# A change to a kernel

A Trainium2 kernel in raw Bass. Each change is traced through the code before it is run; then its result is given, and at the end why.

## The inputs

From the reference program:

~~~python
kernel_name = 'mk_lm_tower_d1_tok_ids256_r4_1cde92'
~~~

The reference program's inputs, by name, type and shape:

~~~text
x: int32 [64, 128]
L0_tok_freq_bands: float32 [32]
L0_tok_w1: float32 [64, 128]
L0_tok_b1: float32 [128]
L0_tok_gamma: float32 [128]
L0_tok_beta: float32 [128]
L0_tok_w2: float32 [128, 64]
L0_tok_b2: float32 [64]
L0_attn_in_proj_w: float32 [644, 64]
L0_attn_conv_w: float32 [384, 1, 4]
L0_attn_conv_b: float32 [384]
L0_attn_dt_bias: float32 [4]
L0_attn_A_log: float32 [4]
L0_attn_D: float32 [4]
L0_attn_norm_w: float32 [256]
L0_attn_out_proj_w: float32 [64, 256]
L0_ffn_Wg: float32 [8, 64]
L0_ffn_bg: float32 [8]
L0_ffn_W1: float32 [8, 256, 64]
L0_ffn_b1: float32 [8, 256]
L0_ffn_W2: float32 [8, 64, 256]
L0_ffn_b2: float32 [8, 64]
~~~

## The kernel

This version passes the check below. Parts that the changes do not touch are left out, as marked.

~~~python
from contextlib import ExitStack
import numpy as np
import concourse.bass as bass
from concourse import mybir
F32 = mybir.dt.float32
F16 = mybir.dt.float16
I32 = mybir.dt.int32
U32 = mybir.dt.uint32
ALU = mybir.AluOpType
ACT = mybir.ActivationFunctionType
AX = mybir.AxisListType
NSEQ, T = 64, 128
D, HID = 64, 128
NF = 32
DI, NH, HD, NS, KW = 256, 4, 64, 64, 4
NXBC = DI + 2 * NS
NIN = DI + NXBC + NH
E, EH = 8, 256
GB = 4
NG = NSEQ // GB
GT = GB * T
NK = 3 * NF + 1
PAD = 3
SW = PAD + T + 1
NQ = 2 * E
LN_EPS = 1e-5
WSCALE = 256.0
MASKED = -1e30
NCH = 4
NP = E // 2
def constants():
# ... lines 32 to 36 left out
    dft[:, 0] = np.tile(cos, (1, 3))
    dft[:, 1] = np.tile(-sin, (1, 3))
# ... lines 39 to 45 left out
    return {
# ... lines 47 to 51 left out
        "iota": np.tile(np.arange(E, dtype=np.float32), (128, 1)),
    }
def build(nc, inp, out):
    with ExitStack() as ctx:
        def sb(name, shape, dt=F32):
            return ctx.enter_context(nc.sbuf_tensor(name, shape, dt))
        def sem(name):
            return ctx.enter_context(nc.semaphore(name))
        bank = [ctx.enter_context(nc.psum_tensor(f"bank{i}", [128, 512], F32)) for i in range(8)]
# ... lines 61 to 89 left out
        bg = sb("bg", [128, E])
        ew1_hi = sb("ew1_hi", [128, E * EH], F16)
        ew1_lo = sb("ew1_lo", [128, E * EH], F16)
        eb1 = sb("eb1", [128, NQ])
        ew2 = sb("ew2", [128, NQ, D])
# ... lines 95 to 106 left out
        coef = sb("coef", [NK, NSEQ])
        h = sb("h", [128, NG, GB, 2, D])
        ut_parts = sb("ut_parts", [128, NSEQ, SW], F16)
        ut_pair = sb("ut_pair", [128, NSEQ, SW], F16)
# ... lines 111 to 125 left out
        cs_dram = nc.dram_tensor("cs_dram", [NSEQ * NH, T], F32).ap()
        csb = sb("csb", [128, GB * NH, T])
        dec = sb("dec", [128, GB, NH, T])
# ... lines 129 to 156 left out
        share_dram = nc.dram_tensor("share_dram", [E, GT], F32).ap()
# ... lines 158 to 161 left out
        res = sb("res", [128, GB, D])
        ew1 = dec[:, :, :, :].rearrange("p b h t -> p (b h t)")
        csb_flat = csb[:, :, :].rearrange("p a t -> p (a t)")
        win = csb_flat[:, 0:NIN]
# ... lines 166 to 173 left out
        mixer_loaded = sem("mixer_loaded")
        bigloaded = sem("bigloaded")
        poolset = sem("poolset")
        utset = sem("utset")
# ... lines 178 to 181 left out
        mix_weights = sem("mix_weights")
        scaled = sem("scaled")
        expert_weights = sem("expert_weights")
        spec_ps = sem("spec_ps")
        m2_ready = sem("m2_ready")
# ... lines 187 to 218 left out
        csb_loaded = sem("csb_loaded")
# ... lines 220 to 289 left out
        big_loads = [
# ... lines 291 to 298 left out
            (bg[:, :], inp["bg"].partition_broadcast(128)),
            (ew1[0:D, :], inp["ew1T"]), (ew1[D:128, :], inp["ew1T"]),
            (eb1[:, :], inp["eb1"].rearrange("e (j p) -> p (e j)", j=2)),
            (ew2[:, :, :], inp["ew2T"].rearrange("(q p) d -> p q d", p=128)),
            (eb2[:, :], inp["eb2"].rearrange("(p e) d -> (e d) p", e=2)),
        ]
        NIDS, NTOKEN, NMIXER, NBIG = len(ids_loads), len(token_loads), len(mixer_loads), len(big_loads)
        DVE_TURNS = [1, 3, 5, 7, 9]
        def half(q):
            return 2 * (2 * (q // 4) + q % 2) + (q % 4) // 2
        def hid_done(q, f):
            on_act = [t for t in range(NQ) if t not in DVE_TURNS]
            done, turns = (hid_dve, DVE_TURNS) if q in DVE_TURNS else (hid_act, on_act)
            return done, len(turns) * f + (turns.index(q) + 1)
        def live(g):
            return not isinstance(g, int) or 0 <= g < NG
        def at(k, n):
            return isinstance(k, int) and k == n
        def after(g, n):
            return not isinstance(g, int) or g >= n
        def stretch(eng, step, lead, unroll, end, steps, extra={}):
            def written_out(k):
                step(k, k % unroll)
                if k in extra:
                    extra[k]()
            for k in range(lead):
                written_out(k)
            with eng.Fori(0, (end - lead) // unroll) as i:
                for s in range(unroll):
                    step(i * unroll + (lead + s), (lead + s) % unroll)
            for k in range(end, steps):
                written_out(k)
        def half_cols(a):
            return slice(a * NSEQ * NH // 2, (a + 1) * NSEQ * NH // 2)
        def down_bank(k, p):
            return bank[p if p >= 2 and at(k, NG + 1) else 6 + p % 2]
        T_LEAD, T_END, T_STEPS = 6, 12, NG + 5
        L_LEAD, L_STEPS = 4, NG + 3
        @block.sync
        def _(sp_):
            for dst, src in ids_loads:
                sp_.dma_start(dst, src, allow_slow_non_contiguous=True).then_inc(ids_loaded, 16)
            for dst, src in token_loads:
                sp_.dma_start(dst, src, allow_slow_non_contiguous=True).then_inc(token_loaded, 16)
            for dst, src in mixer_loads:
                sp_.dma_start(dst, src, allow_slow_non_contiguous=True).then_inc(mixer_loaded, 16)
            sp_.wait_ge(bias_zeroed, 1)
            sp_.dma_start(bias_row[D - 1:D, :], inp["convb"].rearrange("(a c) -> a c", a=1)) \
               .then_inc(bias_loaded, 16)
            def save_sums(a):
                sp_.wait_ge(csT_ready, a + 1)
                sp_.dma_start(cs_dram[a * 128:(a + 1) * 128, :], csT[:, a, :]).then_inc(cs_saved, 16)
                sp_.wait_ge(cs_saved, 16 * (a + 1))
            save_sums(0)
            def step(k, slot):
                m, f, r = k, k - 2, k - 4
                if at(k, 3):
                    save_sums(1)
                if live(m):
                    if after(m, 1):
                        sp_.wait_ge(exponent_ready, m * GB)
                    sp_.dma_start(csb[:, :, :], cs_dram[bass.ts(m, GB * NH), :].partition_broadcast(128)) \
                       .then_inc(csb_loaded, 16)
                if live(r):
                    sp_.wait_ge(res_ready, r + 1)
                    sp_.dma_start(out[bass.ts(r, GB)].rearrange("b t d -> t b d"), res[:, :, :]) \
                       .then_inc(stored, 16)
                if live(f):
                    sp_.wait_ge(combT_ready, f + 1)
                    if after(f, 1):
                        sp_.wait_ge(share_loaded, 32 * f)
                    sp_.dma_start(share_dram, combT[:, :]).then_inc(share_saved, 16)
                    if after(f, 1):
                        sp_.wait_ge(prod_ready, NP * f)
                    sp_.wait_ge(share_saved, 16 * f + 16)
                    for e in range(2):
                        sp_.dma_start(share[e * D:(e + 1) * D, :, :],
                                      share_dram.rearrange("(p e) t -> e p t", e=2)[e].partition_broadcast(D)) \
                           .then_inc(share_loaded, 16)
            stretch(sp_, step, L_LEAD, 1, NG, L_STEPS + 1)
            sp_.wait_ge(stored, 16 * NG)
        @block.gpsimd
        def _(pool):
            pool.memset(mhalf_w[:, :], -0.5).then_inc(poolc, 1)
            pool.memset(coef[:, :], 1.0).then_inc(poolset, 1)
            pool.memset(mhalf[:, :], -0.5).then_inc(poolc, 1)
            pool.memset(wz_lo[:, :], 0.0).then_inc(poolset, 1)
            pool.memset(bias_row[:, :], 0.0).then_inc(bias_zeroed, 1)
            pool.memset(ut_parts[:, :, 0:PAD], 0.0).then_inc(utset, 1)
            pool.memset(ut_pair[:, :, 0:PAD + 1], 0.0).then_inc(utset, 1)
            pool.memset(udup[:, :, :, :, D - 1:D], 1.0).then_inc(const_rows, 1)
            pool.wait_ge(m2_ready, 1)
            pool.wait_ge(poolc, 2)
            def inverse(c):
                cols = bass.ts(c, NSEQ // NCH)
                pool.tensor_tensor(inv[:, cols], m2[:, cols], mhalf_w[:, cols], ALU.pow).then_inc(inv_ready, 1)
            inverse(0)
            def step(k, slot):
                w, f, c = k, k - 1, k - 3
                ws, fs, cs_ = slot, (slot - 1) % 2, (slot - 1) % 2
                if live(w):
                    if isinstance(w, int):
                        pool.wait_ge(coef_ready, w // (NG // NCH) + 1)
                    if after(w, 2):
                        pool.wait_ge(h_ps, w - 1)
                    pool.tensor_tensor(wsc[:, ws], w1c[:, None, :].to_broadcast([NK, GB, HID]),
                                       coef[:, bass.ts(w, GB), None].to_broadcast([NK, GB, HID]),
                                       ALU.mult).then_inc(wsc_ready, 1)
                if isinstance(k, int) and k < NCH - 1:
                    inverse(k + 1)
                if live(c):
                    pool.wait_ge(h1_ready, c + 1)
                    if after(c, 2):
                        pool.wait_ge(ssq2_ready, c - 1)
                    pool.tensor_tensor(csq[:, cs_], h[:, c, :, 1, :], h[:, c, :, 1, :], ALU.mult) \
                        .then_inc(csq_ready, 1)
                if live(f):
                    pool.wait_ge(var1_ready, f + 1)
                    if after(f, 2):
                        pool.wait_ge(hn_ready, f - 1)
                    pool.tensor_tensor(rstd1[:, fs], var1[:, fs], mhalf[:, :], ALU.pow).then_inc(rstd1_ready, 1)
                if live(c):
                    pool.wait_ge(var2_ready, c + 1)
                    if after(c, 2):
                        pool.wait_ge(u_ready, c - 1)
                    pool.tensor_tensor(rstd2[:, cs_], var2[:, cs_], mhalf[:, :], ALU.pow).then_inc(rstd2_ready, 1)
                if at(k, 3):
                    pool.wait_ge(bigloaded, 16 * NBIG)
                    pool.tensor_tensor(dskip_eye[:, :, :], ident[:, None, :].to_broadcast([128, NH, T]),
                                       dskip[:, :, None].to_broadcast([128, NH, T]), ALU.mult).then_inc(skip_ready, 1)
                    pool.memset(ones[:, :], 1.0).then_inc(poolset, 1)
                    pool.memset(euler[:, :], float(np.e)).then_inc(poolc, 1)
                    pool.wait_ge(scaled, 2)
                    pool.tensor_tensor(ew1_lo[:, :], ew1[:, :], ew1_hi[:, :], ALU.subtract) \
                        .then_inc(expert_weights, 1)
            stretch(pool, step, T_LEAD, 2, T_END, T_STEPS)
            def lstep(k, slot):
                m, o, f, r = k, k - 1, k - 2, k - 3
                def skip(b):
                    if live(m):
                        pool.wait_ge(mix_ready, GB * m + (b + 1))
                        pool.tensor_tensor(dec[:, b], dec[:, b], dskip_eye[:, :, :], ALU.add).then_inc(skip_ready, 1)
                def add_pair(p):
                    if live(f) and not at(k, NG + 1):
                        pool.wait_ge(prod_ready, NP * f + (p + 1))
                        if p > 1:
                            pool.wait_ge(acc_sum, (NP - 1) * f + (p - 1))
                        pool.tensor_tensor(prod[:, 0, :], prod[:, 0, :], prod[:, p, :], ALU.add) \
                            .then_inc(acc_sum, 1)
                if live(r) and not at(k, L_STEPS - 1):
                    pool.wait_ge(prod_ready, NP * r + NP)
                    pool.wait_ge(acc_sum, (NP - 1) * r + (NP - 2))
                    if after(r, 1):
                        pool.wait_ge(out_ps, r)
                    pool.tensor_tensor(acc[:, :], prod[:, 0, :], prod[:, NP - 1, :], ALU.add).then_inc(acc_sum, 1)
                if live(f):
                    pool.wait_ge(gap_ready, f + 1)
                    pool.tensor_tensor(egap[:, :], euler[:, :], gap[:, :], ALU.pow).then_inc(egap_ready, 1)
                if live(o):
                    pool.wait_ge(ysq_ready, o + 1)
                    if after(o, 1):
                        pool.wait_ge(yssq_ps, o)
                    pool.tensor_tensor(ysum[:, :], ysq[:, 0, :], ysq[:, 1, :], ALU.add).then_inc(ysum_ready, 1)
                if live(o):
                    pool.wait_ge(yvar_ready, o + 1)
                    pool.tensor_tensor(yrstd[:, :], yvar[:, :], mhalf[:, :], ALU.pow).then_inc(yrstd_ready, 1)
                skip(0)
                skip(1)
                skip(2)
                if live(o):
                    pool.wait_ge(h2_ready, o + 1)
                    pool.tensor_tensor(hsq2[:, :, :], h[:, o, :, 1, :], h[:, o, :, 1, :], ALU.mult) \
                        .then_inc(hsq2_ready, 1)
                skip(3)
                if live(o):
                    pool.wait_ge(var3_ready, o + 1)
                    pool.tensor_tensor(rstd3[:, :], var3[:, :], mhalf[:, :], ALU.pow).then_inc(rstd3_ready, 1)
                add_pair(1)
                add_pair(2)
            stretch(pool, lstep, L_LEAD, 1, NG, L_STEPS)
        @block.scalar
        def _(act):
            for dst, src in big_loads:
                act.dma_start(dst, src, allow_slow_non_contiguous=True).then_inc(bigloaded, 16)
            act.wait_ge(token_loaded, 16 * NTOKEN)
            def step(k, slot):
                f, b, d = k - 1, k - 2, k - 4
                fs, bs = (slot - 1) % 2, slot
                if live(f):
                    act.wait_ge(h_ps, f + 1)
                    if after(f, 2):
                        act.wait_ge(var1_ready, f - 1)
                    for j in range(GB):
                        ins = act.activation(hsq[:, fs, j, :], bank[fs][:, j * T:(j + 1) * T], ACT.Square,
                                             accum_out=ssq1[:, fs, j:j + 1])
                    ins.then_inc(ssq1_ready, 1)
                if live(b):
                    act.wait_ge(hnT_ps, b + 1)
                    if after(b, 2):
                        act.wait_ge(h1_ps, b - 1)
                    act.activation(gel[:, bs, :], bank[2 + bs][:, :], ACT.Gelu, bias=beta[:, :],
                                   scale=gamma[:, :]).then_inc(gel_ready, 1)
                if live(d):
                    act.wait_ge(uT_ps, d + 1)
                    act.wait_ge(utset, 2)
                    uT = bank[5][:, :].rearrange("p (b t) -> p b t", b=GB)
                    act.activation(ut_pair[D:128, bass.ts(d, GB), PAD + 1:PAD + T + 1], uT[D:128], ACT.Copy) \
                       .then_inc(uhi_ready, 1)
                    act.activation(ut_parts[0:D, bass.ts(d, GB), PAD:PAD + T], uT[0:D], ACT.Copy) \
                       .then_inc(uhi_ready, 1)
                if live(d):
                    act.wait_ge(uhi_ready, 2 * d + 2)
                    act.activation(ut_pair[0:D, bass.ts(d, GB), PAD:PAD + T],
                                   ut_parts[0:D, bass.ts(d, GB), PAD:PAD + T], ACT.Copy).then_inc(pair_ready, 1)
                if at(k, 2):
                    act.wait_ge(bigloaded, 16 * NBIG)
                    act.activation(ew1[:, :], ew1[:, :], ACT.Copy, scale=WSCALE).then_inc(scaled, 1)
                    act.wait_ge(scaled, 1)
                    act.activation(ew1_hi[:, :], ew1[:, :], ACT.Copy).then_inc(scaled, 1)
            def soft_exp(a):
                if a == 0:
                    act.activation(aneg[:, :], aneg[:, :], ACT.Exp).then_inc(aexp, 1)
                act.wait_ge(sp_dve, 3 * a + 1)
                act.activation(sp[1][:, half_cols(a)], sp[1][:, half_cols(a)], ACT.Exp).then_inc(sp_act, 1)
            def soft_ln(a):
                act.wait_ge(sp_dve, 3 * a + 2)
                act.activation(sp[0][:, half_cols(a)], sp[2][:, half_cols(a)], ACT.Ln).then_inc(sp_act, 1)
            stretch(act, step, T_LEAD, 2, T_END, T_STEPS, {13: lambda: soft_exp(0), 14: lambda: soft_ln(0)})
            def lstep(k, slot):
                m, o, f = k, k - 1, k - 2
                def relu(q):
                    if live(f):
                        act.wait_ge(hid_ps, NQ * f + (q + 1))
                        if q >= 4 or after(f, 1):
                            act.wait_ge(down_done, NQ * f + (q - 3))
                        act.activation(hid[:, q % 4, :], bank[4 + q % 2][:, :], ACT.Relu,
                                       bias=eb1[:, half(q):half(q) + 1]) \
                           .then_inc(hid_act, 1)
                def silu_x(i):
                    if i == 0 and after(m, 2):
                        act.wait_ge(y_ps, 2 * m - 2)
                    act.wait_ge(x_ps, 2 * m + (i + 1))
                    act.activation(xs[:, slot, 2 * i:2 * i + 2].rearrange("p b h d -> p (b h d)"), bank[2 * i][:, :],
                                   ACT.Silu, scale=1.0 / WSCALE).then_inc(xs_ready, 1)
                def silu_z(i):
                    act.wait_ge(z_ps, 2 * m + (i + 1))
                    if i == 0 and after(m, 1):
                        act.wait_ge(yg_ready, 2 * m)
                    act.activation(zs[:, i, :], bank[3 - i][:, :], ACT.Silu, scale=1.0 / WSCALE) \
                       .then_inc(zs_ready, 1)
                def decay(b):
                    if live(m):
                        act.wait_ge(exponent_ready, GB * m + (b + 1))
                        act.activation(dec[:, b], dec[:, b], ACT.Exp).then_inc(decay_ready, 1)
                if live(m):
                    silu_x(0)
                if live(m):
                    silu_z(0)
                    silu_x(1)
                if live(o):
                    act.wait_ge(yg_ready, 2 * o + 2)
                    if after(o, 1):
                        act.wait_ge(ysum_ready, o)
                    act.activation(ysq[:, :, :], yg[:, :, :], ACT.Square).then_inc(ysq_ready, 1)
                relu(0)
                if live(m):
                    act.wait_ge(bc_ps, m + 1)
                    if after(m, 1):
                        act.wait_ge(g_ps, m)
                    act.activation(bT[:, :], bank[0][0:NS, :], ACT.Silu,
                                   scale=1.0 / WSCALE).then_inc(bc_ready, 1)
                    act.activation(cT[:, :], bank[0][NS:128, :], ACT.Silu,
                                   scale=1.0 / WSCALE).then_inc(bc_ready, 1)
                relu(2)
                if live(f):
                    act.wait_ge(combT_ps, f + 1)
                    if after(f, 1):
                        act.wait_ge(share_saved, 16 * f)
                    act.activation(combT[:, :], bank[1][0:E, :], ACT.Copy).then_inc(combT_ready, 1)
                relu(4)
                if live(m):
                    silu_z(1)
                relu(6)
                for b in range(GB):
                    decay(b)
                if at(k, 0):
                    soft_exp(1)
                    soft_ln(1)
                relu(8)
                relu(10)
                relu(11)
                relu(12)
                relu(13)
                relu(14)
                relu(15)
            stretch(act, lstep, L_LEAD, 2, NG, L_STEPS)
        @block.vector
        def _(dve):
            count = [0]
            def link(ins):
                count[0] += 1
                ins.then_inc(dvec, 1)
                dve.wait_ge(dvec, count[0])
            dve.wait_ge(ids_loaded, 16 * NIDS)
            dve.tensor_copy(idsf[:, :], ids[:, :]).then_inc(ids_ready, 1)
            link(dve.tensor_reduce(rowsum[0:NK, 0:1], w1x[:, :], AX.X, ALU.add))
# ... lines 605 to 616 left out
            def coefficients(c):
                cols = bass.ts(c, NSEQ // NCH)
                dve.wait_ge(inv_ready, c + 1)
                link(dve.tensor_tensor(im2[0:NF, cols], m2[0:NF, cols], zero[0:NF, cols], ALU.subtract))
                link(dve.scalar_tensor_tensor(coef[0:NF, cols], im2[0:NF, cols], freq[:, :], inv[0:NF, cols],
                                              ALU.mult, ALU.mult))
                link(dve.tensor_tensor(coef[NF:2 * NF, cols], im[NF:2 * NF, cols], inv[NF:2 * NF, cols], ALU.mult))
                link(dve.tensor_tensor(re[2 * NF:, cols], re[2 * NF:, cols], inv[2 * NF:, cols], ALU.mult))
                dve.tensor_tensor(coef[2 * NF:3 * NF, cols], re[2 * NF:, cols], zero[2 * NF:, cols], ALU.add) \
                   .then_inc(coef_ready, 1)
# ... lines 627 to 634 left out
            def input_weights():
                dve.wait_ge(mixer_loaded, 16 * NMIXER)
                link(dve.tensor_tensor(win[:, :], win[:, :], wlast[:, :], ALU.subtract))
                link(dve.tensor_scalar(win[:, :], win[:, :], WSCALE, None, ALU.mult))
                dve.wait_ge(poolset, 2)
                for d0, s0, n in ((0, 0, DI), (DI, DI + NXBC, NH)):
                    link(dve.tensor_copy(wz_hi[:, d0:d0 + n], win[:, s0:s0 + n]))
                    link(dve.tensor_tensor(wz_lo[0:D, d0:d0 + n], win[0:D, s0:s0 + n], wz_hi[0:D, d0:d0 + n],
                                           ALU.subtract))
                dve.sem_inc(dt_weights, 1)
            def conv_weights(j):
                tap = taps[:, KW - 1 - j, :]
                link(dve.tensor_tensor(tap, win[:, DI:DI + NXBC], tap, ALU.mult))
                if j == 0:
                    dve.wait_ge(bias_loaded, 16)
                    link(dve.scalar_tensor_tensor(tap, bias_row[:, :], WSCALE, tap, ALU.mult, ALU.add))
                link(dve.tensor_copy(wc_hi[:, j, :], tap))
                rows = slice(0, D) if j % 2 == 0 else slice(D, 128)
                link(dve.tensor_tensor(wc_lo[rows, j // 2, :], tap[rows], wc_hi[rows, j, :], ALU.subtract))
                dve.sem_inc(mix_weights, 1)
            def late_weights():
                dve.wait_ge(bigloaded, 16 * NBIG)
                for a in range(2):
                    link(dve.tensor_scalar(wo[:, a, 0, :], wo[:, a, 0, :], normw[:, a:a + 1], None, ALU.mult))
                    link(dve.tensor_reduce(rowsum[:, 0:1], wo[:, a, 0, :], AX.X, ALU.add))
                    link(dve.tensor_scalar(rowsum[:, 1:2], rowsum[:, 0:1], -1.0 / D, None, ALU.mult))
                    link(dve.tensor_scalar(wo[:, a, 1, :], wo[:, a, 0, :], rowsum[:, 1:2], None, ALU.add))
                link(dve.tensor_scalar(wg[:, :], wg[:, :], WSCALE, None, ALU.mult))
                link(dve.tensor_copy(wg_hi[:, :], wg[:, :]))
                link(dve.tensor_tensor(wg_lo[:, :], wg[:, :], wg_hi[:, :], ALU.subtract))
                link(dve.tensor_scalar(eb1[:, :], eb1[:, :], WSCALE, None, ALU.mult))
                link(dve.tensor_scalar(ew2[:, :, :], ew2[:, :, :], 1.0 / WSCALE, None, ALU.mult))
                dve.sem_inc(expert_weights, 1)
            def step(k, slot):
                f, b, c, d, e = k - 1, k - 2, k - 3, k - 4, k - 5
                fs, bs, cs_, ds_ = (slot - 1) % 2, slot, (slot - 1) % 2, slot
                if live(b):
                    dve.wait_ge(rstd1_ready, b + 1)
                    if after(b, 2):
                        dve.wait_ge(hnT_ps, b - 1)
                    dve.tensor_tensor(hn[:, bs], bank[bs][:, :].rearrange("p (b c) -> p b c", b=GB),
                                      rstd1[:, bs, :, None].to_broadcast([128, GB, HID]),
                                      ALU.mult).then_inc(hn_ready, 1)
                if live(c):
                    dve.wait_ge(h1_ps, c + 1)
                    dve.tensor_tensor(h[:, c], bank[4][:, :].rearrange("p (b i d) -> p b i d", b=GB, i=2),
                                      b2x[:, None, :, :].to_broadcast([128, GB, 2, D]), ALU.add) \
                       .then_inc(h1_ready, 1)
                if live(d):
                    dve.wait_ge(rstd2_ready, d + 1)
                    if after(d, 2):
                        dve.wait_ge(uT_ps, d - 1)
                    dve.tensor_tensor(udup[:, ds_, :, :, 0:D - 1],
                                      h[:, d, :, 1, None, 0:D - 1].to_broadcast([128, GB, 2, D - 1]),
                                      rstd2[:, ds_, :, None, None].to_broadcast([128, GB, 2, D - 1]),
                                      ALU.mult).then_inc(u_ready, 1)
                if live(f):
                    dve.wait_ge(ssq1_ready, f + 1)
                    dve.tensor_scalar(var1[:, fs], ssq1[:, fs], 1.0 / HID, LN_EPS, ALU.mult, ALU.add) \
                       .then_inc(var1_ready, 1)
                if live(c):
                    dve.wait_ge(csq_ready, c + 1)
                    dve.tensor_reduce(ssq2[:, cs_], csq[:, cs_], AX.X, ALU.add).then_inc(ssq2_ready, 1)
                    dve.wait_ge(ssq2_ready, c + 1)
                    dve.tensor_scalar(var2[:, cs_], ssq2[:, cs_], 1.0 / D, LN_EPS, ALU.mult, ALU.add) \
                       .then_inc(var2_ready, 1)
                if live(e):
                    dve.wait_ge(dt_ps, e + 1)
                    dve.tensor_scalar(dt[:, bass.ts(e, GB * NH)], bank[6][:, 0:GB * NH], 1.0 / WSCALE, None,
                                      ALU.mult).then_inc(dt_copied, 1)
                if live(d):
                    uT = bank[5][:, :].rearrange("p (b t) -> p b t", b=GB)
                    dve.wait_ge(uhi_ready, 2 * d + 1)
                    dve.tensor_tensor(ut_parts[D:128, bass.ts(d, GB), PAD:PAD + T], uT[D:128],
                                      ut_pair[D:128, bass.ts(d, GB), PAD + 1:PAD + T + 1], ALU.subtract) \
                       .then_inc(ulo_ready, 1)
                if isinstance(k, int) and k < NCH - 1:
                    coefficients(k + 1)
                if at(k, 1):
                    input_weights()
                if isinstance(k, int) and 2 <= k < 2 + KW:
                    conv_weights(k - 2)
            def soft_start(a):
                dve.wait_ge(dt_copied, NG // 2 * (a + 1))
                v = dt[:, half_cols(a)].rearrange("p (b h) -> p b h", h=NH)
                link(dve.tensor_tensor(v, v, dtbias[:, None, :].to_broadcast([128, NSEQ // 2, NH]), ALU.add))
                dve.scalar_tensor_tensor(sp[1][:, half_cols(a)], dt[:, half_cols(a)], -1.0, dt[:, half_cols(a)],
                                         ALU.mult, ALU.min).then_inc(sp_dve, 1)
            def soft_middle(a):
                dve.wait_ge(sp_act, 2 * a + 1)
                dve.tensor_scalar(sp[2][:, half_cols(a)], sp[1][:, half_cols(a)], 1.0, None, ALU.add) \
                   .then_inc(sp_dve, 1)
                if a == 0:
                    dve.wait_ge(aexp, 1)
                    link(dve.tensor_scalar(aneg[:, :], aneg[:, :], -1.0, None, ALU.mult))
            def soft_end(a):
                dve.wait_ge(sp_act, 2 * a + 2)
                lnw, e_, w = (t[:, half_cols(a)] for t in sp)
                one = csT[:, a, :]
                link(dve.tensor_scalar(one, w, 1.0, None, ALU.is_equal))
                link(dve.tensor_tensor(lnw, lnw, one, ALU.add))
                link(dve.tensor_tensor(lnw, lnw, e_, ALU.mult))
                link(dve.scalar_tensor_tensor(w, w, -1.0, one, ALU.add, ALU.add))
                link(dve.reciprocal(e_, w))
            def soft_last(a):
                lnw, e_, w = (t[:, half_cols(a)] for t in sp)
                link(dve.tensor_tensor(lnw, lnw, e_, ALU.mult))
                link(dve.scalar_tensor_tensor(dt[:, half_cols(a)], dt[:, half_cols(a)], 0.0, lnw, ALU.max, ALU.add))
                link(dve.tensor_tensor(e_.rearrange("p (b h) -> p b h", h=NH),
                                       dt[:, half_cols(a)].rearrange("p (b h) -> p b h", h=NH),
                                       aneg[:, None, :].to_broadcast([128, NSEQ // 2, NH]), ALU.mult))
                dve.sem_inc(sp_dve, 1)
            def take_sums(a):
                dve.wait_ge(cs_ps, a + 1)
                dve.tensor_copy(cs[:, half_cols(a)], bank[7][:, 0:128]).then_inc(cs_ready, 1)
            def take_transposed(a):
                dve.wait_ge(csT_ps, a + 1)
                dve.tensor_copy(csT[:, a, :], bank[7][:, 128:256]).then_inc(csT_ready, 1)
            stretch(dve, step, T_LEAD, 2, T_END, T_STEPS,
                    {12: lambda: soft_start(0), 14: lambda: soft_middle(0), 15: lambda: soft_end(0),
                     16: lambda: soft_last(0), 17: lambda: take_sums(0), 18: lambda: take_transposed(0)})
            soft_start(1)
            late_weights()
            def lstep(k, slot):
                m, o, f, r = k, k - 1, k - 2, k - 3
                def relu(q):
                    if live(f):
                        dve.wait_ge(hid_ps, NQ * f + (q + 1))
                        if q >= 4 or after(f, 1):
                            dve.wait_ge(down_done, NQ * f + (q - 3))
                        dve.tensor_scalar(hid[:, q % 4, :], bank[4 + q % 2][:, :], eb1[:, half(q):half(q) + 1], 0.0,
                                          ALU.add, ALU.max).then_inc(hid_dve, 1)
                def weigh(p, f):
                    if live(f):
                        dve.wait_ge(down_done, NQ * f + (4 * p + 4))
                        if p == 0 and after(f, 1):
                            dve.wait_ge(acc_sum, (NP - 1) * f)
                        dve.wait_ge(share_loaded, 32 * f + 32)
                        dve.scalar_tensor_tensor(prod[:, p, :], down_bank(f + 2, p)[:, :], eb2[:, p:p + 1],
                                                 share[:, p, :], ALU.add, ALU.mult).then_inc(prod_ready, 1)
                def exponents(b):
                    if live(m):
                        if b == 0:
                            dve.wait_ge(csb_loaded, 16 * m + 16)
                            if after(m, 1):
                                dve.wait_ge(y_ps, 2 * m)
                        for i in range(NH):
                            col = (b * NH + i)
                            ins = dve.scalar_tensor_tensor(dec[:, b, i, :], csb[:, col, :],
                                                           cs[:, bass.ds(m * (GB * NH) + col, 1)], mask[:, :],
                                                           ALU.subtract, ALU.min)
                        ins.then_inc(exponent_ready, 1)
                def mix(b):
                    if live(m):
                        if b == 0:
                            dve.wait_ge(g_ps, m + 1)
                        dve.wait_ge(decay_ready, GB * m + (b + 1))
                        for i in range(NH):
                            ins = dve.scalar_tensor_tensor(dec[:, b, i, :], dec[:, b, i, :],
                                                           dt[:, bass.ds(m * (GB * NH) + (b * NH + i), 1)],
                                                           bank[1][:, b * T:(b + 1) * T], ALU.mult, ALU.mult)
                        ins.then_inc(mix_ready, 1)
                def gate_y(i):
                    if live(m):
                        dve.wait_ge(y_ps, 2 * m + (i + 1))
                        dve.wait_ge(zs_ready, 2 * m + 2)
                        if i == 0 and after(m, 1):
                            dve.wait_ge(o_ps, m)
                        dve.tensor_tensor(yg[:, i, :], bank[2 + i][:, :], zs[:, i, :], ALU.mult) \
                           .then_inc(yg_ready, 1)
                if live(f):
                    dve.wait_ge(u2T_ps, f + 1)
                    if after(f, 1):
                        dve.wait_ge(hid_ps, NQ * f)
                    dve.tensor_copy(u2T[:, :], bank[1][:, :]).then_inc(u2hi_ready, 1)
                    dve.wait_ge(u2hi_ready, f + 1)
                    dve.tensor_tensor(u2T[D:128, :], bank[1][D:128, :], u2T[D:128, :], ALU.subtract) \
                       .then_inc(u2lo_ready, 1)
                weigh(3, r)
                if live(f):
                    dve.wait_ge(s_ps, f + 1)
                    dve.scalar_tensor_tensor(score[:, :, :], bank[1][:, 0:GB * E].rearrange("p (b e) -> p b e", b=GB),
                                             1.0 / WSCALE, bg[:, None, :].to_broadcast([128, GB, E]),
                                             ALU.mult, ALU.add).then_inc(gate, 1)
                    dve.wait_ge(gate, 7 * f + 1)
                exponents(0)
                if live(f):
                    for b in range(GB):
                        ins = dve.max(top[:, b, :], score[:, b, :])
                    ins.then_inc(gate, 1)
                    dve.wait_ge(gate, 7 * f + 2)
                    if after(f, 1):
                        dve.wait_ge(egap_ready, f)
                    dve.tensor_tensor(gap[:, :], top[:, :, 1], top[:, :, 0], ALU.subtract).then_inc(gap_ready, 1)
                    for b in range(GB):
                        ins = dve.max_index(topi[:, b, :], top[:, b, :], score[:, b, :])
                    ins.then_inc(gate, 1)
                relu(1)
                if live(f):
                    dve.wait_ge(gate, 7 * f + 3)
                    dve.tensor_copy(topf[:, :, :], topi[:, :, 0:2]).then_inc(gate, 1)
                    dve.wait_ge(egap_ready, f + 1)
                    dve.tensor_scalar(gsum[:, :], egap[:, :], 1.0, None, ALU.add).then_inc(gate_sum, 1)
                    dve.wait_ge(gate_sum, 2 * f + 1)
                    dve.reciprocal(prob[:, 0, :], gsum[:, :]).then_inc(gate_sum, 1)
                    dve.wait_ge(gate_sum, 2 * f + 2)
                    dve.tensor_tensor(prob[:, 1, :], egap[:, :], prob[:, 0, :], ALU.mult).then_inc(gate, 1)
                    dve.wait_ge(gate, 7 * f + 4)
                    for i in range(2):
                        ins = dve.tensor_tensor(pick[:, i], iota[:, None, :].to_broadcast([128, GB, E]),
                                                topf[:, :, i, None].to_broadcast([128, GB, E]), ALU.is_equal)
                    ins.then_inc(gate, 1)
                    dve.wait_ge(gate, 7 * f + 6)
                    ins = dve.tensor_tensor(pick[:, :], pick[:, :],
                                            prob[:, :, :, None].to_broadcast([128, 2, GB, E]), ALU.mult)
                    ins.then_inc(gate_mul, 1)
                    dve.wait_ge(gate_mul, f + 1)
                    if after(f, 1):
                        dve.wait_ge(combT_ps, f)
                    dve.tensor_tensor(comb[:, :, :], pick[:, 0], pick[:, 1], ALU.add).then_inc(gate, 1)
                if at(k, 2):
                    take_sums(1)
                relu(3)
                if at(k, 2):
                    take_transposed(1)
                relu(5)
                exponents(1)
                relu(7)
                exponents(2)
                exponents(3)
                if at(k, 1):
                    soft_end(1)
                    soft_last(1)
# ... lines 868 to 884 left out
                mix(3)
                if at(k, 0):
                    soft_middle(1)
                weigh(1, f)
# ... lines 889 to 909 left out
                gate_y(1)
            stretch(dve, lstep, L_LEAD, 1, NG, L_STEPS)
        @block.tensor
        def _(pe):
# ... lines 914 to 919 left out
            def step(k, slot):
# ... lines 921 to 929 left out
                if live(c):
                    if at(c, 0):
                        pe.wait_ge(tok_weights, 1)
                    pe.wait_ge(gel_ready, c + 1)
# ... lines 934 to 946 left out
                if live(e):
                    if at(e, 0):
                        pe.wait_ge(dt_weights, 1)
                    pe.wait_ge(ulo_ready, e + 1)
# ... lines 951 to 958 left out
                if live(d):
                    if at(d, 0):
                        pe.wait_ge(const_rows, 1)
                    pe.wait_ge(u_ready, d + 1)
# ... lines 963 to 969 left out
            def running_sums(a):
                pe.wait_ge(sp_dve, 3 * a + 3)
                if a == 1:
                    pe.wait_ge(csT_ready, 1)
                pe.matmul(bank[7][:, 0:128], upto[:, :], sp[1][:, half_cols(a)], start=True, stop=True) \
                  .then_inc(cs_ps, 1)
            def turn_sums(a):
                pe.wait_ge(cs_ready, a + 1)
                pe.transpose(bank[7][:, 128:256], cs[:, half_cols(a)], ident[:, :]).then_inc(csT_ps, 1)
            stretch(pe, step, T_LEAD, 2, T_END, T_STEPS, {17: lambda: running_sums(0), 18: lambda: turn_sums(0)})
            pe.wait_ge(mix_weights, KW)
            pe.wait_ge(pair_ready, NG)
            conv_parts = [(ut_parts, PAD - j, wc_hi[:, j, :]) for j in range(KW)] + \
                         [(ut_pair, PAD - 2 * j, wc_lo[:, j, :]) for j in range(KW // 2)]
            def lstep(k, slot):
# ... lines 985 to 1000 left out
                def project_z(i):
                    if i == 0 and live(o):
                        pe.wait_ge(yg_ready, 2 * o + 2)
                    if i == 1:
                        pe.wait_ge(xs_ready, 2 * m + 2)
                    for n, w_ in enumerate((wz_hi, wz_lo)):
                        ins = pe.matmul(bank[3 - i][:, :], w_[:, i * 128:(i + 1) * 128],
                                        ut_parts[:, bass.ts(m, GB), PAD:PAD + T], start=(n == 0), stop=(n == 1))
                    ins.then_inc(z_ps, 1)
                def project_bc():
                    pe.wait_ge(xs_ready, 2 * m + 1)
                    for n, (u, c0, w_) in enumerate(conv_parts):
                        ins = pe.matmul(bank[0][:, :], w_[:, DI:NXBC], u[:, bass.ts(m, GB), c0:c0 + T],
                                        start=(n == 0), stop=(n == len(conv_parts) - 1))
                    ins.then_inc(bc_ps, 1)
                def up(q):
                    if q == 0:
                        pe.wait_ge(u2lo_ready, f + 1)
                    if q >= 2:
                        pe.wait_ge(*hid_done(q - 2, f))
                    elif after(f, 1):
                        pe.wait_ge(*hid_done(NQ + q - 2, f - 1))
                    for n, w_ in enumerate((ew1_hi, ew1_lo)):
                        ins = pe.matmul(bank[4 + q % 2][:, :], w_[:, half(q) * 128:(half(q) + 1) * 128], u2T[:, :],
                                        start=(n == 0), stop=(n == 1))
                    ins.then_inc(hid_ps, 1)
                def down(q):
                    p, e, j = q // 4, q % 2, (q % 4) // 2
                    pe.wait_ge(*hid_done(q, f))
                    if q % 4 == 0 and p >= 2 and at(k, NG + 1):
                        pe.wait_ge(yvar_ready, NG)
                    elif q % 4 == 0 and (p >= 2 or after(f, 1)):
                        pe.wait_ge(prod_ready, NP * f + (p - 1))
                    if q == 4 and at(k, 2):
                        pe.wait_ge(csT_ready, 2)
                    pe.matmul(down_bank(k, p)[e * D:(e + 1) * D, :], ew2[:, half(q), :], hid[:, q % 4, :],
                              start=(j == 0), stop=(j == 1)).then_inc(down_done, 1)
# ... lines 1038 to 1048 left out
                if live(f):
                    if at(k, 2):
                        pe.wait_ge(expert_weights, 2)
                    pe.wait_ge(u2lo_ready, f + 1)
                    for j in range(GB):
# ... lines 1054 to 1059 left out
                for n in range(NQ // 2):
                    if live(f):
                        up(2 * n)
                        up(2 * n + 1)
                        if n:
                            down(2 * n - 2)
                            down(2 * n - 1)
                    if n == 0 and at(k, 2):
                        running_sums(1)
                    if n == 0 and live(m):
                        project_bc()
                    if n == 1 and at(k, 2):
                        turn_sums(1)
                    if n == 1 and live(f):
# ... lines 1074 to 1109 left out
                    if n == 6 and live(r):
                        if at(k, L_STEPS - 1):
                            parts = [prod[:, p, :] for p in range(NP)]
                            pe.wait_ge(prod_ready, NP * NG)
                        else:
                            parts = [acc[:, :]]
# ... lines 1116 to 1128 left out
                if live(m):
# ... lines 1130 to 1132 left out
                    for i in range(2):
# ... lines 1134 to 1140 left out
                        ins.then_inc(y_ps, 1)
            stretch(pe, lstep, L_LEAD, 2, NG, L_STEPS)
CONSTS = constants()
def kernel(**a):
    from concourse import bacc
    from concourse.bass_utils import run_bass_kernel_spmd
    def lay(x):
        return np.ascontiguousarray(np.asarray(x))
# ... lines 1149 to 1165 left out
    inp = {n: nc.dram_tensor(f"in_{n}", list(x.shape), mybir.dt.from_np(x.dtype), kind="ExternalInput").ap()
           for n, x in arrays.items()}
    out = nc.dram_tensor("out_tower", [NSEQ, T, D], F32, kind="ExternalOutput").ap()
# ... lines 1169 to 1172 left out
~~~

## The check

Each version is built for the chip and then run in the instruction-level simulator with its race detector on. The run must end, and the outputs must be finite and agree with the reference within bounds. A version can fail by a data race, a semaphore race, a deadlock, NaN or inf, wrong values, a read of memory that it has not written, or a refusal by the build. The simulator fills memory that was never written with NaN and refuses most reads of bytes that still belong to an earlier tile.

## Change 1, to the kernel above

~~~diff
--- before.py
+++ after.py
@@ -422,16 +422,16 @@
                     if after(c, 2):
                         pool.wait_ge(u_ready, c - 1)
                     pool.tensor_tensor(rstd2[:, cs_], var2[:, cs_], mhalf[:, :], ALU.pow).then_inc(rstd2_ready, 1)
-                if at(k, 3):
+                if at(k, NG):
                     pool.wait_ge(bigloaded, 16 * NBIG)
                     pool.tensor_tensor(dskip_eye[:, :, :], ident[:, None, :].to_broadcast([128, NH, T]),
                                        dskip[:, :, None].to_broadcast([128, NH, T]), ALU.mult).then_inc(skip_ready, 1)
                     pool.memset(ones[:, :], 1.0).then_inc(poolset, 1)
                     pool.memset(euler[:, :], float(np.e)).then_inc(poolc, 1)
-                    pool.wait_ge(scaled, 2)
-                    pool.tensor_tensor(ew1_lo[:, :], ew1[:, :], ew1_hi[:, :], ALU.subtract) \
-                        .then_inc(expert_weights, 1)
             stretch(pool, step, T_LEAD, 2, T_END, T_STEPS)
+            pool.wait_ge(scaled, 2)
+            pool.tensor_tensor(ew1_lo[:, :], ew1[:, :], ew1_hi[:, :], ALU.subtract) \
+                .then_inc(expert_weights, 1)
             def lstep(k, slot):
                 m, o, f, r = k, k - 1, k - 2, k - 3
                 def skip(b):
@@ -510,13 +510,14 @@
                     act.wait_ge(uhi_ready, 2 * d + 2)
                     act.activation(ut_pair[0:D, bass.ts(d, GB), PAD:PAD + T],
                                    ut_parts[0:D, bass.ts(d, GB), PAD:PAD + T], ACT.Copy).then_inc(pair_ready, 1)
-                if at(k, 2):
+                if at(k, NG + 2):
                     act.wait_ge(bigloaded, 16 * NBIG)
                     act.activation(ew1[:, :], ew1[:, :], ACT.Copy, scale=WSCALE).then_inc(scaled, 1)
                     act.wait_ge(scaled, 1)
                     act.activation(ew1_hi[:, :], ew1[:, :], ACT.Copy).then_inc(scaled, 1)
             def soft_exp(a):
                 if a == 0:
+                    act.wait_ge(bigloaded, 16 * NBIG)
                     act.activation(aneg[:, :], aneg[:, :], ACT.Exp).then_inc(aexp, 1)
                 act.wait_ge(sp_dve, 3 * a + 1)
                 act.activation(sp[1][:, half_cols(a)], sp[1][:, half_cols(a)], ACT.Exp).then_inc(sp_act, 1)
@@ -716,6 +717,8 @@
                     conv_weights(k - 2)
             def soft_start(a):
                 dve.wait_ge(dt_copied, NG // 2 * (a + 1))
+                if a == 0:
+                    dve.wait_ge(bigloaded, 16 * NBIG)
                 v = dt[:, half_cols(a)].rearrange("p (b h) -> p b h", h=NH)
                 link(dve.tensor_tensor(v, v, dtbias[:, None, :].to_broadcast([128, NSEQ // 2, NH]), ALU.add))
                 dve.scalar_tensor_tensor(sp[1][:, half_cols(a)], dt[:, half_cols(a)], -1.0, dt[:, half_cols(a)],
~~~

### Trace

1. The diff, in order.
 - Pool `step`: the block at `at(k, 3)` moves to `at(k, NG)`, k = 16. It touches `dskip_eye`, `ones`, `euler`, and the increments of `skip_ready`, `poolset` and `poolc`.
 - Pool: `wait_ge(scaled, 2)` and the subtract `ew1_lo = ew1 - ew1_hi` leave that block and follow `stretch(pool, step, ...)`. They touch `ew1`, `ew1_hi`, `ew1_lo`, `expert_weights`.
 - ACT `step`: scaling of `ew1` and the copy to `ew1_hi` move from k = 2 to k = 18.
 - ACT `soft_exp(0)`: adds a wait on `bigloaded`.
 - DVE `soft_start(0)`: adds a wait on `bigloaded`.

2. Do the moved blocks still run once? NG = 64 // 4 = 16, T_LEAD = 6, T_END = 12, T_STEPS = 21. `stretch` writes out k = 0..5, loops over 6..11 with a symbolic k, and writes out 12..20. Both 16 and 18 are plain integers in the last range, so `at` is true exactly once for each. `scaled` reaches 2 at ACT step 18. Pool waits for 2 only after its own step 20. This closes.

3. Can the later Pool block at k = 16 starve a waiter? The printed early waits are `dve.wait_ge(poolset, 2)` in `input_weights`, met by the memsets of `coef` and `wz_lo`, and `pool.wait_ge(poolc, 2)`, met by the two `mhalf` memsets. Neither needs the third increment. `euler` is first read by Pool in `lstep` k = 2, after its memset. The consumers of `skip_ready` and `ones` on PE are left out, so nothing is claimed about them. No printed wait forms a cycle.

4. Who covers the big loads once ACT's early wait is gone? ACT formerly waited on `bigloaded` at k = 2, before `aneg` was used. Now `soft_exp(0)`, run after k = 13, waits for `16 * NBIG` before touching `aneg`. DVE's `soft_start(0)` reads `dtbias` after its own new wait, and the `aneg` multiply in `soft_middle(0)` comes after that. `running_sums(0)` reads `upto` after `sp_dve` 3, which follows DVE's wait. `ew1` is read at ACT step 18 after its own retained wait. Pool waits at k = 16 before reading `dskip`. These close on printed waits; where `upto` is loaded is left out.

5. Does ACT's chain on `ew1` hold? The scale increments `scaled`, ACT waits for 1, then copies to `ew1_hi` and increments it to 2. Pool waits for 2 before reading both. The fp16 and fp32 operands lie in SBUF and are the same as before, so they are legal for both engines. PE waits for `expert_weights` at 2 in `lstep` k = 2, with one increment from Pool and one from `late_weights`. The write of `ew1_lo` is ordered before its use.

6. What else owns the bytes of `ew1`? The line `ew1 = dec[:, :, :, :].rearrange("p b h t -> p (b h t)")` makes it a view of `dec`: 4 * 4 * 128 = 2048 fp32 elements, equal to E * EH = 2048. Every write to `dec` must therefore come after the last read of `ew1`. That last read is now Pool's subtract after its step 20.

7. The first write to `dec` is DVE's `exponents(0)` in `lstep` k = 0. With m = 0, its waits are `dve.wait_ge(csb_loaded, 16)` alone, since `after(m, 1)` is false for y_ps. The source of `csb_loaded` is SP's DMA at its step 0, which follows `save_sums(0)`, which follows `csT_ready` 1 from DVE's own `take_transposed(0)` after step 18. That chain runs DVE, SP, DVE and never enters Pool's subtract.

8. Does something earlier on DVE order it? DVE's last wait on Pool in `step` is `rstd2_ready` 16 at k = 19 (d = 15). Pool posts that at its step 18 (c = 15), before the subtract. DVE step 19 also waits for `uhi_ready` 31, posted at ACT step 19, which follows ACT's `ew1` work at step 18 on a queue the Trainium skill (ScalarE/VectorE/GpSimdE queues, PSUM page) calls strict FIFO. That concerns ACT's accesses only. Step 20 waits for `dt_ps` 16, from PE. `soft_start(1)` waits for `dt_copied` 16, and `late_weights` waits for `bigloaded` and then only increments `expert_weights`. At k = 0 in `lstep`, `u2T`, `weigh` and the gate are not live. No wait names an event after Pool's subtract.

9. Do `exponents(1..3)` gain an order? They have no wait of their own and follow on the same queue at k = 0; the parts printed between them are not live. Pool's own work on `dec` (`skip`) follows DVE's `mix_ready`, so it does not hold back the exponents. PE's wait for `expert_weights` 2 comes at k = 2, after all four blocks of group 0 have been written. The ordering comes too late.

10. Did the earlier placement have an order? With the subtract at Pool k = 3, Pool's later `rstd2_ready` increments came after it, and DVE waited on them through 16. The move past `stretch` puts the subtract after every such increment, so that cover is lost.

11. Is the overlap feasible? ACT's two passes over 2048 elements end before ACT step 19, and Pool's subtract starts after them. The Trainium skill's GPSIMD page measures a two-input add of N = 2048 fp32 at 4497 ns on that engine. Meanwhile DVE runs step 19's remainder, step 20, `soft_start(1)` and `late_weights`, of comparable length. Port contention may delay either side but orders nothing. If DVE is first, the low halves in `ew1_lo` come from exponents rather than weights.

12. Does `csb` share the fault? `win` aliases it, but its last read is in `conv_weights(3)` at DVE k = 5, before `csT_ready`. It closes there.

13. Weighing: loads, counts and step numbers hold. The one fault is a write-after-read on `dec`/`ew1` between DVE's `exponents` at `lstep` k = 0 and Pool's subtract, with no semaphore path in the printed lines. Wrong values could follow on some schedules, but the unordered pair exists on all of them and should be met first. The forecast is a data race reported on those bytes.

Verdict before the run: it fails with a data race (chance of passing: 6 in 100).

### Result

The version failed with a data race.

~~~text
RaceCondition: Single-core race (core 0)
WRITE(dec) without proper synchronization with prior op READ(dec) which is Pool instruction #85, but this WRITE is only synchronized with Pool instructions through #84.
Prior Instruction I-371 :  PL TensorTensor wait:S[scaled]>=2 out=[dt.float16@ew1_lo_set:[[2048, 128], [1, 2048]]] in=[dt.float32@dec_set:[[2048, 128], [1, 2048]], dt.float16@ew1_hi_set:[[2048, 128], [1, 2048]]] op=AluOpType.subtract  update:S[expert_weights]++1
Current Instruction I-1816 : DVE TensorScalarPtr wait:S[csb_loaded]>=16 out=[dt.float32@dec_set:[[2048, 128], [1, 128]]] in=[dt.float32@csb_set:[[2048, 128], [1, 128]], dt.float32@cs_set:[[256, 128], [1, 1]], dt.float32@mask_set:[[128, 128], [1, 128]]] op0=AluOpType.subtract reverse0=False op1=AluOpType.min reverse1=False apply_transpose=False is_tensor_scalar_addr=False is_scalar_tensor_tensor=True is_tensor_tensor_scan=False negate_second_output=False 
~~~

## Trying a fix

Steps 6 to 8 found this: Pool instruction #85, I-371, is the subtract reading `dec` as `ew1`; I-1816 is `exponents(0)`, covered only through #84. DVE must wait for both `expert_weights` increments, Pool's and its own, before any `lstep` write; no other printed place repeats the slip.

~~~diff
--- before.py
+++ after.py
@@ -759,4 +759,5 @@
             soft_start(1)
             late_weights()
+            dve.wait_ge(expert_weights, 2)
             def lstep(k, slot):
                 m, o, f, r = k, k - 1, k - 2, k - 3
~~~

Only Pool's subtract and `late_weights` are seen to increment `expert_weights`, so a count of 2 implies that the subtract has finished, and through `scaled` ACT's passes too. By then DVE has supplied everything Pool and ACT need from it in `step`, so no printed wait closes a cycle. The remaining risk is a second race behind this one, in left-out readers of `ones`, `dskip_eye` or the big loads; that seems small. Chance of passing: 89 in 100.

The patched version passed the check.

The run confirms that DVE's wait for `expert_weights` 2 closes the reported pair and that no second fault shows in the check; the patched version was not run on a chip. The patch cures the fault and keeps every move of the change. No excess order arises, since at k = 0 `exponents(0)` is DVE's first live work. It gives up only the overlap of DVE's entry to `lstep` with Pool's subtract.

## Why change 1 failed

The rule is from the code and the message: reuse of aliased bytes by another engine needs a semaphore path from the last read to the next write. Before the change, Pool's `rstd2_ready` increments after the subtract at k = 3, which DVE waited for up to 16, gave that path. The Trainium skill's overview page says engines synchronise only through semaphores, so a chip could overwrite `ew1` before Pool reads it and spoil `ew1_lo`, depending on timing (not run).

The trace in hindsight. The forecast was right. Steps 6 to 8 decided it: the alias, the lone `csb_loaded` wait, and no DVE wait past Pool's last `rstd2_ready`. Step 10 names correctly what protected the passing kernel.

Step 8 is false where it says `late_weights` waits for `bigloaded` "and then only increments `expert_weights`": it first runs 13 linked DVE instructions, 8 in the loop and 5 after. The finding stands, since none waits on Pool. Step 11's "of comparable length" is a guess without numbers. Steps 3 and 4 rightly leave the PE consumers and the load of `upto` to left-out lines. The patched version passed with those moves in place, so the check found no second fault there.

To carry over. When work on an aliased buffer is moved later on one engine, find the last increment by that engine that the next writer of the shared bytes waits for, directly or through other engines, and check that the moved access still precedes it.
